# A change to a kernel

A Trainium2 kernel in raw Bass. Each change is traced through the code before it is run; then its result is given, and at the end why.

## The inputs

From the reference program:

~~~python
kernel_name = 'mk_perceiver_d1_seqx_r4_c18f9a'
~~~

The reference program's inputs, by name, type and shape:

~~~text
x: float32 [32, 64, 256]
ctx_1024: float32 [32, 1601, 256]
L0_xattn_W_Q: float32 [256, 256]
L0_xattn_b_Q: float32 [256]
L0_xattn_W_K: float32 [256, 256]
L0_xattn_b_K: float32 [256]
L0_xattn_W_V: float32 [256, 256]
L0_xattn_b_V: float32 [256]
L0_xattn_W_O: float32 [256, 256]
L0_xattn_b_O: float32 [256]
L0_attn_Win: float32 [256, 1024]
L0_attn_bin: float32 [1024]
L0_attn_Wx: float32 [512, 48]
L0_attn_bx: float32 [48]
L0_attn_Wdt: float32 [16, 512]
L0_attn_bdt: float32 [512]
L0_attn_A_log: float32 [512, 16]
L0_attn_Dp: float32 [512]
L0_attn_Wout: float32 [512, 256]
L0_attn_bout: float32 [256]
L0_ffn_router_w: float32 [8, 256]
L0_ffn_router_b: float32 [8]
L0_ffn_w1: float32 [8, 1024, 256]
L0_ffn_b1: float32 [8, 1024]
L0_ffn_w2: float32 [8, 256, 1024]
L0_ffn_b2: float32 [8, 256]
~~~

## The kernel

This version passes the check below. Parts that the changes do not touch are left out, as marked.

~~~python
import concourse.bass as bass
from concourse import mybir
from contextlib import ExitStack
F32 = mybir.dt.float32
F32R = mybir.dt.float32r
ACT = mybir.ActivationFunctionType
ALU = mybir.AluOpType
AX = mybir.AxisListType.X
P = 128
BATCH, LATENTS, DIM = 32, 64, 256
KEYS = 1601
TOK = BATCH * LATENTS
TT = TOK // P
# ... lines 14 to 19 stand in the diff
KI = INNER // P
EXPERTS, FF = 8, 1024
KF = FF // P
CHUNKS = [(0, 512), (512, 512), (1024, 512), (1536, KEYS - 1536)]
TILES = [(s, min(P, KEYS - s)) for s in range(0, KEYS, P)]
NT = len(TILES)
KEYS_EVEN = KEYS + KEYS % 2
VW = HD + 1
class Names:
    pass
def even(n):
    return n + n % 2
def column_tiles(v):
    return v.rearrange("(m p) -> p m", p=P)
def normalize_and_transpose(nc, tag, x_tok, xn, xn_T, ident, clear=None, load=None):
    with ExitStack() as ctx:
        stats = ctx.enter_context(nc.sbuf_tensor(f"{tag}_stats", [P, TT, 6], F32))
        mean_var = ctx.enter_context(nc.sbuf_tensor(f"{tag}_mean_var", [P, TT, 2], F32))
        rstd = ctx.enter_context(nc.sbuf_tensor(f"{tag}_rstd", [P, TT], F32))
        banks = [ctx.enter_context(nc.psum_tensor(f"{tag}_T{i}", [P, BANK], F32)) for i in range(8)]
        stats_ready = ctx.enter_context(nc.semaphore(f"{tag}_stats_ready"))
        var_ready = ctx.enter_context(nc.semaphore(f"{tag}_var_ready"))
        rooted = ctx.enter_context(nc.semaphore(f"{tag}_rooted"))
        inverted = ctx.enter_context(nc.semaphore(f"{tag}_inverted"))
        normed = ctx.enter_context(nc.semaphore(f"{tag}_normed"))
        transposed = ctx.enter_context(nc.semaphore(f"{tag}_transposed"))
        block = ctx.enter_context(nc.Block())
        GROUPS = 4
        GT = TT // GROUPS
        if load is not None:
# ... lines 50 to 52 left out
        if clear is not None:
# ... lines 54 to 57 left out
        def _(dve):
            def statistics(g):
# ... lines 60 to 65 left out
                nc.vector.tensor_scalar(rstd[:, g * GT:(g + 1) * GT], mean_var[:, g * GT:(g + 1) * GT, 1], EPS, None,
                                        ALU.add).then_inc(var_ready, 1)
            def normalize(g):
# ... lines 69 to 72 left out
                for t in range(g * GT, (g + 1) * GT):
                    nc.vector.tensor_scalar(xn[:, t, :], x_tok[:, t, :], mean_var[:, t, 0:1], rstd[:, t:t + 1],
                                            ALU.subtract, ALU.mult).then_inc(normed, 1)
            for g in range(GROUPS):
# ... lines 77 to 79 left out
            normalize(GROUPS - 1)
        @block.tensor
        def _(pe):
            for g in range(GROUPS):
                pe.wait_ge(normed, (g + 1) * GT)
                for k in range(KD):
                    for j in range(GT):
                        last = nc.tensor.transpose(banks[g * KD + k][:, j * P:(j + 1) * P],
                                                   xn[:, g * GT + j, k * P:(k + 1) * P], ident[:, :])
                    last.then_inc(transposed, 1)
        @block.scalar
        def _(act):
# ... lines 92 to 94 left out
            def copy(g):
                for k in range(KD):
                    act.wait_ge(transposed, g * KD + k + 1)
                    nc.scalar.copy(xn_T[:, k, g * BANK:(g + 1) * BANK], banks[g * KD + k][:, :])
            for g in range(GROUPS):
# ... lines 100 to 102 left out
            copy(GROUPS - 2)
            copy(GROUPS - 1)
def load_constants(nc, d, s):
    with ExitStack() as ctx:
        loaded = ctx.enter_context(nc.semaphore("constants_loaded"))
        filled = ctx.enter_context(nc.semaphore("constants_filled"))
# ... lines 109 to 114 left out
        def _(pool):
            nc.gpsimd.memset(s.ident[:, :], 0.0).then_inc(filled, 1)
            pool.wait_ge(filled, 1)
            nc.gpsimd.affine_select(out=s.ident[:, :], in_=s.ident[:, :], compare_op=ALU.not_equal, fill=1.0,
                                    base=0, pattern=[[-1, P]], channel_multiplier=1).then_inc(filled, 1)
def project_queries(nc, d, s, xn_T):
    with ExitStack() as ctx:
        wq = ctx.enter_context(nc.sbuf_tensor("wq", [P, KD, DIM], F32))
# ... lines 123 to 134 stand in the diff
            for dst, src in ((wq, d.W_Q), (wk, d.W_K), (wv, d.W_V)):
                sp.dma_start(dst[:, :, :], src.rearrange("(k p) n -> p k n", p=P)).then_inc(loaded, 16)
            sp.dma_start(bq[:, :], column_tiles(d.b_Q), allow_slow_non_contiguous=True).then_inc(loaded, 16)
# ... lines 138 to 151 stand in the diff
            dve.wait_ge(loaded, 80)
            nc.vector.tensor_copy(s.wk_hi[:, :, :], wk[:, :, :]).then_inc(hi_made, 1)
            nc.vector.tensor_copy(s.wv_hi[:, :, :], wv[:, :, :]).then_inc(hi_made, 1)
            dve.wait_ge(hi_made, 2)
            for lo, whole, hi in ((s.wk_lo, wk, s.wk_hi), (s.wv_lo, wv, s.wv_hi)):
                nc.vector.tensor_tensor(lo[:, :, :], whole[:, :, :], hi[:, :, :].bitcast(F32), ALU.subtract) \
# ... lines 158 to 163 stand in the diff
            n = 0
# ... lines 165 to 171 stand in the diff
                                                start=(k == 0), stop=(k == KD - 1))
                    last.then_inc(projected, 1)
                    n += 1
        @block.scalar
        def _(act):
            n = 0
# ... lines 178 to 185 stand in the diff
for c in range(len(CHUNKS)):
    for unit in [("k", m, c) for m in range(KD)] + [("v", j) for j in (2 * c, 2 * c + 1) if 2 * j < NT]:
        UNITS += [unit] + waiting[:2]
        waiting = waiting[2:]
    UNITS += waiting
    waiting = [("max", pair, c) for pair in range(HEADS // 2)]
UNITS += waiting
UNITS += [("row", m) for m in range(KD)]
WORK_BANKS = 3
NU = len(UNITS)
UNITS += [None] * (-NU % WORK_BANKS)
# ... lines 197 to 204 left out
STORE_CREDIT = 16
def attention(nc, d, s, batches=BATCH):
    with ExitStack() as ctx:
        def sb(name, shape, dt=F32):
            return ctx.enter_context(nc.sbuf_tensor(name, shape, dt))
        def sem(name):
# ... lines 211 to 221 stand in the diff
        probs = [sb(f"probs{i}", [P, HEADS * LATENTS]) for i in range(2)]
        mixed = [sb(f"mixed{i}", [P, 4 * LATENTS]) for i in range(2)]
        work = [ctx.enter_context(nc.psum_tensor(f"work{i}", [P, BANK], F32)) for i in range(WORK_BANKS)]
        scores = [ctx.enter_context(nc.psum_tensor(f"scores{i}", [P, KD * BANK], F32)) for i in range(2)]
        acc = ctx.enter_context(nc.psum_tensor("acc", [P, BANK], F32))
        ctx_loaded = [sem(f"ctx_loaded{i}") for i in range(2)]
# ... lines 228 to 230 left out
        key_hi_done = sem("key_hi_done")
        unit_evacuated = sem("unit_evacuated")
        values_copied = sem("values_copied")
        maxima_done = sem("maxima_done")
        q_masked = sem("q_masked")
# ... lines 236 to 243 left out
        NC = len(CHUNKS)
        n_v = sum(u is not None and u[0] == "v" for u in UNITS)
        pairs = (batches - 1) // 2
        def wait_evacuated(engine, b, u):
            of_engine = [i for i in range(NU) if (UNITS[i][0] == "v") == (UNITS[u][0] == "v")]
            engine.wait_ge(values_copied if UNITS[u][0] == "v" else unit_evacuated,
                           b * len(of_engine) + of_engine.index(u) + 1)
        @block.sync
        def _(sp):
            def load(b):
                for c, (start, size) in enumerate(CHUNKS):
                    g = b * NC + c
                    if not isinstance(b, int) or g >= 2:
                        sp.wait_ge(lo_split, g - 1)
                    sp.dma_start(s.ctx_whole[c % 2][:, :, 0:size],
                                 d.ctx_T[bass.ds(b, 1), :, start:start + size]
                                 .rearrange("a (k p) s -> p (a k) s", p=P)).then_inc(ctx_loaded[c % 2], 16)
            load(0)
            with sp.Fori(1, batches) as b:
                load(b)
        @block.gpsimd
        def _(pool):
            def mask_queries(b, par, tokens):
# ... lines 267 to 280 stand in the diff
                n = even(CHUNKS[c][1])
                pool.wait_ge(hi_split, b * NC + c + 1)
# ... lines 283 to 289 stand in the diff
                    for c in range(2):
                        split(b + 1, c)
            split(0, 0)
            split(0, 1)
            prepare(0, 0)
            if pairs:
# ... lines 296 to 300 left out
        def _(dve):
            def split(b, c):
                g = b * NC + c
                n = even(CHUNKS[c][1])
                dve.wait_ge(ctx_loaded[c % 2], (b * (NC // 2) + c // 2 + 1) * 16)
# ... lines 306 to 309 left out
                    .then_inc(hi_split, 1)
            def unit(b, par, u):
                kind = UNITS[u][0]
                dve.wait_ge(unit_done, b * NU + u + 1)
                bank = work[u % WORK_BANKS]
                if kind == "k":
# ... lines 316 to 325 stand in the diff
                        .then_inc(unit_evacuated, 1)
                    if u == SPREAD - 1:
                        wait_evacuated(dve, b, u)
                        nc.vector.tensor_reduce(neg_max[par][:, :], max_part[par][:, :, :], AX, ALU.max, negate=True) \
                            .then_inc(maxima_done, 1)
                else:
                    nc.vector.tensor_copy(max_all[par][:, UNITS[u][1], :], bank[:, :]).then_inc(unit_evacuated, 1)
            def prepare(b, par, units, more):
                for u in units:
                    if UNITS[u][0] != "v":
                        unit(b, par, u)
                    if u in LAST_OF_CHUNK:
                        c = LAST_OF_CHUNK.index(u) + 2
                        if c < NC:
                            split(b, c)
                        elif more:
                            split(b + 1, c - NC)
            def shift(b, par, t):
                n = b * NT + t
                rows = TILES[t][1]
                bank = scores[(par * NT + t) % 2][0:rows, :]
                dve.wait_ge(scores_ready, n + 1)
                nc.vector.tensor_tensor(bank, bank, max_all[par][0:rows, :, :].rearrange("p m n -> p (m n)"),
                                        ALU.add).then_inc(scores_shifted, 1)
# ... lines 350 to 367 left out
            attend(batches - 1, 1, False)
        @block.scalar
        def _(act):
            def unit(b, par, u):
                if UNITS[u][0] == "k":
                    _, m, c = UNITS[u]
# ... lines 374 to 381 stand in the diff
                    rows = TILES[2 * j][1]
                    act.wait_ge(unit_done, b * NU + u + 1)
                    nc.scalar.copy(
                        s.values[par][0:rows, 2 * j:2 * j + tiles, :, 0:HD],
                        work[u % WORK_BANKS][0:rows, 0:tiles * DIM].rearrange("p (t h e) -> p t h e", t=tiles, h=HEADS)) \
                        .then_inc(values_copied, 1)
            def attend(b, par, ahead):
                for t in range(NT):
                    n = b * NT + t
                    slot = (par * NT + t) % 2
                    rows = TILES[t][1]
                    act.wait_ge(scores_shifted, n + 1)
                    act.wait_ge(probs_used, n + 1)
                    nc.scalar.activation(probs[slot][0:rows, :], scores[slot][0:rows, :], ACT.Exp,
                                         scale=1.0 / HD ** 0.5).then_inc(exp_done, 1)
# ... lines 397 to 404 left out
                act.dma_start(d.mixed[bass.ds(b, 1), :, :].rearrange("a p n -> p a n"),
# ... lines 406 to 421 left out
        def _(pe):
            def unit(b, par, u):
                if UNITS[u] is None:
                    return
                kind = UNITS[u][0]
                bank = work[u % WORK_BANKS]
                if not isinstance(b, int) or b * NU + u - WORK_BANKS >= 0:
                    if u >= WORK_BANKS:
                        wait_evacuated(pe, b, u - WORK_BANKS)
                    else:
                        wait_evacuated(pe, b - 1, min(u + len(UNITS) - WORK_BANKS, NU - 1))
                if kind == "k":
                    _, m, c = UNITS[u]
                    n = even(CHUNKS[c][1])
                    if m == 0:
                        pe.wait_ge(lo_split, b * NC + c + 1)
                    cols = slice(m * P, (m + 1) * P)
                    parts = [(w, x, k) for w, x in ((s.wk_hi, ctx_hi), (s.wk_hi, ctx_lo), (s.wk_lo, ctx_hi))
                             for k in range(KD)]
                    for i, (w, x, k) in enumerate(parts):
                        last = nc.tensor.matmul(bank[:, 0:n], w[:, k, cols], x[c % 2][:, k, 0:n],
                                                start=(i == 0), stop=(i == len(parts) - 1))
                elif kind == "v":
                    j = UNITS[u][1]
                    c = j // 2
                    for i, t in enumerate(range(2 * j, min(2 * j + 2, NT))):
                        start, rows = TILES[t]
                        at = start - CHUNKS[c][0]
                        parts = [(x, w, k) for k in range(KD)
                                 for x, w in ((ctx_hi, s.wv_hi), (ctx_hi, s.wv_lo), (ctx_lo, s.wv_hi))]
                        for n, (x, w, k) in enumerate(parts):
                            last = nc.tensor.matmul(bank[0:rows, i * DIM:(i + 1) * DIM],
                                                    x[c % 2][:, k, at:at + rows], w[:, k, :],
                                                    start=(n == 0), stop=(n == len(parts) - 1))
                elif kind == "max":
                    _, pair, c = UNITS[u]
                    start, size = CHUNKS[c]
# ... lines 459 to 467 stand in the diff
                    for j in range(4):
                        last = nc.tensor.matmul(bank[:, j * P:(j + 1) * P],
                                                neg_max[par][:, 4 * m + j:4 * m + j + 1].to_broadcast([P, P]),
                                                s.ident[:, :], start=True, stop=True)
                last.then_inc(unit_done, 1)
            def score(b, par, t, m):
                start, rows = TILES[t]
                bank = scores[(par * NT + t) % 2]
                if m == 0:
# ... lines 477 to 487 stand in the diff
                rows = TILES[t][1]
                if half == 0:
                    pe.wait_ge(exp_done, b * NT + t + 1 + CREDIT)
                if half == 0 and t == 0:
                    pe.wait_ge(acc_copied, b + 1)
                    wait_evacuated(pe, b, max(u for u in range(NU) if UNITS[u][0] == "v"))
                p = probs[(par * NT + t) % 2]
                for g in range(2 * half, 2 * half + 2):
                    for j in range(4):
                        h = 4 * g + j
                        last = nc.tensor.matmul(
                            acc[32 * j:32 * j + VW, par * DIM + g * LATENTS:par * DIM + (g + 1) * LATENTS],
                            s.values[par][0:rows, t, h, :], p[0:rows, h * LATENTS:(h + 1) * LATENTS],
                            start=(t == 0 and g == 0), stop=(t == NT - 1), skip_group_check=True)
                if half == 1:
                    last.then_inc(probs_used, 1)
# ... lines 504 to 522 left out
                with pe.Fori(0, pairs) as i:
                    attend(i * 2, 0, True)
                    attend(i * 2 + 1, 1, True)
            attend(batches - 2, 0, True)
            attend(batches - 1, 1, False)
def attention_memory(nc, ctx):
# ... lines 529 to 535 stand in the diff
    s.values = [sb(f"values{i}", [P, NT, HEADS, VW]) for i in range(2)]
    return s
def attention_output(nc, d, s):
    with ExitStack() as ctx:
        def sb(name, shape, dt=F32):
            return ctx.enter_context(nc.sbuf_tensor(name, shape, dt))
        def sem(name):
            return ctx.enter_context(nc.semaphore(name))
        G = HEADS // 4
        PAIR = P // LATENTS
        CB = BANK // LATENTS
        CT = BANK // P
        mixed = sb("mixed_b", [P, BATCH, G, LATENTS])
        mixed_T = sb("mixed_T", [P, G, TOK])
        row_of = sb("row_of", [P, P, 32])
        inverse = sb("inverse", [P, G * LATENTS])
# ... lines 552 to 554 left out
        spread = [ctx.enter_context(nc.psum_tensor(f"o_spread{i}", [P, PAIR, G * LATENTS], F32)) for i in range(4)]
        outs = [ctx.enter_context(nc.psum_tensor(f"o_outs{i}", [P, BANK], F32)) for i in range(4)]
        loaded, cleared, sums_loaded = sem("o_loaded"), sem("o_cleared"), sem("o_sums_loaded")
        mixed_loaded = [sem(f"mixed_loaded{c}") for c in range(TOK // BANK)]
# ... lines 559 to 561 left out
        projected, added, bias_added = sem("o_projected"), sem("o_added"), sem("o_bias_added")
        block = ctx.enter_context(nc.Block())
        NCH = TOK // BANK
        @block.sync
        def _(sp):
            sp.dma_start(inverse[:, :], d.mixed.rearrange("b (j i) n -> b j i n", i=32)[:, :, HD, :]
                         .rearrange("b j n -> (b j) n")).then_inc(sums_loaded, 16)
            for c in range(NCH):
                batches = slice(c * CB, (c + 1) * CB)
# ... lines 571 to 573 left out
        def _(act):
            act.dma_start(bo[:, :], d.b_O.rearrange("(a n) -> a n", a=1).to_broadcast([P, DIM])).then_inc(loaded, 16)
            act.wait_ge(cleared, 2)
            for j in range(4):
                rows = slice(32 * j, 32 * j + HD)
                act.dma_start(wo[rows, :, :], d.W_O.rearrange("(g c e) n -> c e g n", c=4, e=HD)[j]) \
                    .then_inc(loaded, 16)
                act.dma_start(bv[rows, :], d.b_V.rearrange("(g c e) -> c e g", c=4, e=HD)[j],
                              allow_slow_non_contiguous=True).then_inc(loaded, 16)
            act.wait_ge(loaded, 16 * 9)
            for c in range(NCH):
                act.wait_ge(divided, CT * (c + 1))
                for g in range(G):
                    part = mixed_T[:, g, c * BANK:(c + 1) * BANK]
                    nc.scalar.activation(part, part, ACT.Identity, bias=bv[:, g:g + 1]).then_inc(biased, 1)
        @block.gpsimd
        def _(pool):
# ... lines 591 to 594 left out
            nc.gpsimd.affine_select(out=row_of[:, :, :], in_=row_of[:, :, :], compare_op=ALU.not_equal, fill=1.0,
# ... lines 596 to 602 left out
        def _(pe):
            def spread_inverses(c):
                for t in range(CT * c, CT * (c + 1)):
                    if t >= 4:
                        pe.wait_ge(divided, t - 3)
                    for i in range(PAIR):
                        b = PAIR * t + i
                        last = nc.tensor.matmul(spread[t % 4][:, i, :],
                                                row_of[:, 4 * b:4 * b + 4, :].rearrange("p j i -> p (j i)"), inverse[:, :], start=True, stop=True)
                    last.then_inc(spread_done, 1)
            def project(c):
                pe.wait_ge(biased, G * (c + 1))
                for t in range(CT * c, CT * (c + 1)):
                    if t >= 4:
                        pe.wait_ge(added, t - 3)
                    for g in range(G):
                        last = nc.tensor.matmul(outs[t % 4][:, 0:DIM], mixed_T[:, g, t * P:(t + 1) * P],
                                                wo[:, g, :], start=(g == 0), stop=(g == G - 1))
                    last.then_inc(projected, 1)
# ... lines 622 to 630 left out
        def _(dve):
# ... lines 632 to 640 left out
            def add(c):
                for t in range(CT * c, CT * (c + 1)):
                    dve.wait_ge(projected, t + 1)
# ... lines 644 to 654 left out
BC_COLS = 96
NCH = TOK // BANK
def ssm_weights(nc, ctx, s):
    def sb(name, shape):
        return ctx.enter_context(nc.sbuf_tensor(name, shape, F32))
# ... lines 660 to 662 left out
    s.ssm_loaded = ctx.enter_context(nc.semaphore("ssm_loaded"))
    s.ssm_cleared = ctx.enter_context(nc.semaphore("ssm_cleared"))
# ... lines 665 to 682 left out
def ssm_projections(nc, d, s, xn_T):
    with ExitStack() as ctx:
        def sb(name, shape, dt=F32):
            return ctx.enter_context(nc.sbuf_tensor(name, shape, dt))
        def sem(name):
            return ctx.enter_context(nc.semaphore(name))
        BANKS, RING = 8, 6
# ... lines 690 to 695 left out
        banks = [ctx.enter_context(nc.psum_tensor(f"s_bank{i}", [P, BANK], F32)) for i in range(BANKS)]
# ... lines 697 to 720 left out
        def _(pool):
            def lose(n):
                m, cols = piece(n)
                pool.wait_ge(rounded, n + 1)
                nc.gpsimd.tensor_tensor(lost[n % RING][:, :], s.delta[:, m, cols], lost[n % RING][:, :],
                                        ALU.subtract).then_inc(lost_ready, 1)
# ... lines 727 to 735 left out
        def _(pe):
            def bank(n):
# ... lines 738 to 747 left out
            def from_tokens(n, m, cols):
                out = bank(n)
                for k in range(KD):
                    last = nc.tensor.matmul(out[:, :], s.win[:, k, m * P:(m + 1) * P], xn_T[:, k, cols],
                                            start=(k == 0), stop=(k == KD - 1))
                last.then_inc(filled, 1)
            for n in range(PIECES):
                from_tokens(n, *piece(n))
            for c in range(NCH):
# ... lines 757 to 759 left out
                for k in range(KI):
                    last = nc.tensor.matmul(out[0:BC_COLS, :], s.wx[:, k, :], s.xs[:, k, cols],
                                            start=(k == 0), stop=(k == KI - 1))
                last.then_inc(filled, 1)
# ... lines 764 to 773 left out
        def _(act):
# ... lines 775 to 779 left out
            for c in range(NCH):
                act.wait_ge(filled, XP + c + 1)
                nc.scalar.activation(xp[:, c * BANK:(c + 1) * BANK], banks[(XP + c) % BANKS][0:BC_COLS, :],
                                     ACT.Identity, bias=s.bx[:, 0:1]).then_inc(xp_done, 1)
            nc.scalar.activation(s.a[:, :, :], s.a[:, :, :], ACT.Exp)
            def raw(n):
                m, cols = piece(n)
                act.wait_ge(filled, DT + n + 1)
                nc.scalar.activation(s.dtx[:, m, cols], banks[(DT + n) % BANKS][:, :], ACT.Identity,
                                     bias=s.bdt[:, m:m + 1]).then_inc(dt_raw, 1)
# ... lines 790 to 797 left out
            for n in range(PIECES):
# ... lines 799 to 802 left out
                nc.scalar.activation(log[n % RING][:, :], s.delta[:, m, cols], ACT.Ln, bias=1.0).then_inc(dt_log, 1)
            for n in range(PIECES):
# ... lines 805 to 808 left out
                nc.scalar.activation(z[n % 2][:, :], banks[(Z + n) % BANKS][:, :], ACT.Silu,
                                     bias=s.bin[:, KI + m:KI + m + 1]).then_inc(z_done, 1)
        @block.vector
        def _(dve):
# ... lines 813 to 825 left out
            for n in range(PIECES):
# ... lines 827 to 829 left out
                nc.vector.scalar_tensor_tensor(l, v, 0.0, l, ALU.max, ALU.add).then_inc(clamped, 1)
# ... lines 831 to 835 left out
                nc.vector.tensor_tensor(delta, l, lost[n % RING][:, :], ALU.add).then_inc(dt_done, 1)
def ssm_scan(nc, d, s):
    with ExitStack() as ctx:
        def sb(name, shape, dt=F32):
            return ctx.enter_context(nc.sbuf_tensor(name, shape, dt))
        def sem(name):
            return ctx.enter_context(nc.semaphore(name))
# ... lines 843 to 888 left out
        def _(act):
            act.wait_ge(a_signed, 1)
            act.wait_ge(da_cut, KI)
            for half in range(HALVES):
                def decay(n, par, r):
                    for k in range(KI):
                        at_least(act, h_done, r + k + 1 - KI)
                        nc.scalar.activation(by_batch(da[k][:, :])[:, :, 1:],
                                             by_batch(s.delta[:, k, half * HALF:(half + 1) * HALF])[:, :, 1:],
                                             ACT.Exp, scale=s.a[:, k, bass.ds(n, 1)]).then_inc(da_done, 1)
                each_state(act, half, decay)
        @block.gpsimd
        def _(pool):
            for i in range(KI):
                nc.gpsimd.memset(by_batch(da[i][:, :])[:, :, 0:1], 0.0).then_inc(da_cut, 1)
            for half in range(HALVES):
                def terms(n, par, r):
                    pool.wait_ge(bc_loaded[par], loads(half, n, par))
# ... lines 907 to 912 left out
        def _(dve):
            def scan(r, k):
# ... lines 915 to 917 left out
                nc.vector.tensor_tensor_scan(h[k][:, :], da[k][:, :], dbx[k][:, :], 0.0,
                                             ALU.mult, ALU.add).then_inc(h_done, 1)
            def times_c(half, n, par, r, k):
                if k == 0:
                    dve.wait_ge(bc_loaded[par], loads(half, n, par))
# ... lines 923 to 928 left out
            for half in range(HALVES):
# ... lines 930 to 938 left out
                for k in range(KI):
# ... lines 940 to 942 left out
                    dve.wait_ge(summed, (half + 1) * STEPS - KI + k + 1)
                    nc.vector.scalar_tensor_tensor(yk, s.xs[:, k, cols], s.dp[:, k:k + 1], y[k][:, :],
                                                   ALU.mult, ALU.add).then_inc(y_added, 1)
# ... lines 946 to 949 left out
        def _(pe):
            for half in range(HALVES):
                def add_up(n, par, r):
                    for k in range(KI):
                        pe.wait_ge(hc_done, r + k + 1)
                        if half > 0 and isinstance(n, int) and n == 0:
                            pe.wait_ge(y_added, (half - 1) * KI + k + 1)
                        for c in range(HALF // BANK):
                            cols = slice(c * BANK, (c + 1) * BANK)
                            last = nc.tensor.matmul(y[k][:, cols], s.ident[:, :], hc[k % 2][:, cols],
                                                    start=(isinstance(n, int) and n == 0),
                                                    stop=(isinstance(n, int) and n == STATE - 1))
                        last.then_inc(summed, 1)
# ... lines 963 to 967 left out
def at_least(engine, semaphore, value):
    if not isinstance(value, int) or value > 0:
        engine.wait_ge(semaphore, value)
def ssm_output(nc, s):
    with ExitStack() as ctx:
        banks = [ctx.enter_context(nc.psum_tensor(f"out_bank{i}", [P, BANK], F32)) for i in range(4)]
        projected = ctx.enter_context(nc.semaphore("out_projected"))
        added = ctx.enter_context(nc.semaphore("out_added"))
        bias_added = ctx.enter_context(nc.semaphore("out_bias_added"))
# ... lines 977 to 983 left out
        def _(pe):
            for t in range(TT):
                if t >= 4:
                    pe.wait_ge(added, t - 3)
                for k in range(KI):
                    last = nc.tensor.matmul(banks[t % 4][:, 0:DIM], s.y[:, k, t * P:(t + 1) * P], s.wout[:, k, :],
                                            start=(k == 0), stop=(k == KI - 1))
                last.then_inc(projected, 1)
        @block.vector
        def _(dve):
            for t in range(TT):
                dve.wait_ge(bias_added, t + 1)
                dve.wait_ge(projected, t + 1)
                nc.vector.tensor_tensor(s.x_tok[:, t, :], s.x_tok[:, t, :], banks[t % 4][:, 0:DIM], ALU.add) \
                    .then_inc(added, 1)
SLOTS = 256
BLOCKS = (2 * TOK + EXPERTS * (SLOTS - 1)) // SLOTS
ST = SLOTS // P
MAX_NB = TOK // SLOTS
U32 = mybir.dt.uint32
def route(nc, d, s, xn, xn_T):
    with ExitStack() as ctx:
        def sb(name, shape, dt=F32):
            return ctx.enter_context(nc.sbuf_tensor(name, shape, dt))
        def sem(name):
            return ctx.enter_context(nc.semaphore(name))
        E = EXPERTS
# ... lines 1011 to 1013 left out
        earlier = sb("earlier", [P, P])
# ... lines 1015 to 1021 left out
        before = sb("before", [P, TT, E, E])
# ... lines 1023 to 1037 left out
        bank = ctx.enter_context(nc.psum_tensor("r_bank", [P, TT * E], F32))
# ... lines 1039 to 1054 left out
        def _(sp):
            sp.dma_start(rw[:, :, :], d.router_w_T.rearrange("(k p) e -> p k e", p=P)).then_inc(loaded, 16)
            sp.dma_start(rb[:, :], d.router_b.rearrange("(a e) -> a e", a=1).to_broadcast([P, E])).then_inc(loaded, 16)
# ... lines 1058 to 1084 left out
        def _(pe):
            pe.wait_ge(loaded, 32)
            for t in range(TT):
                for k in range(KD):
                    last = nc.tensor.matmul(bank[:, t * E:(t + 1) * E], xn_T[:, k, t * P:(t + 1) * P], rw[:, k, :],
                                            start=(k == 0), stop=(k == KD - 1))
            last.then_inc(routed, 1)
# ... lines 1092 to 1101 left out
        def _(dve):
# ... lines 1103 to 1121 left out
            nc.vector.tensor_tensor(coef[:, :, :], L, over(top[:, :], te), ALU.subtract).then_inc(shifted, 1)
# ... lines 1123 to 1164 left out
def experts(nc, d, s):
    with ExitStack() as ctx:
        def sb(name, shape, dt=F32):
            return ctx.enter_context(nc.sbuf_tensor(name, shape, dt))
# ... lines 1169 to 1181 left out
        rows = [sb(f"rows{i}", [P, ST, DIM]) for i in range(2)]
# ... lines 1183 to 1188 left out
        up = [ctx.enter_context(nc.psum_tensor(f"up{i}", [P, BANK], F32)) for i in range(QUARTERS)]
        turned = ctx.enter_context(nc.psum_tensor("turned", [P, BANK], F32))
        down = [ctx.enter_context(nc.psum_tensor(f"down{i}", [P, BANK], F32)) for i in range(ST)]
# ... lines 1192 to 1276 left out
        def _(act):
# ... lines 1278 to 1284 left out
            def compute(j, par, more):
                act.wait_ge(b1_chosen, j + 1)
                for f in range(KF):
# ... lines 1288 to 1290 left out
                    nc.scalar.activation(hidden[:, f, :], up[q][:, i * SLOTS:(i + 1) * SLOTS], ACT.Gelu,
                                         bias=b1[par][:, f:f + 1]).then_inc(gelu_done, 1)
# ... lines 1293 to 1302 left out
        def _(pe):
            def turn(j, par):
                pe.wait_ge(rows_loaded[par], (j - par) * 8 + 16)
                at_least(pe, x_split, j)
                for k in range(KD):
                    for t in range(ST):
                        last = nc.tensor.transpose(turned[:, (k * ST + t) * P:(k * ST + t + 1) * P],
                                                   rows[par][:, t, k * P:(k + 1) * P], s.ident[:, :])
                last.then_inc(rows_turned, 1)
            def compute(j, par, more):
                pe.wait_ge(w1_split, j + 1)
                pe.wait_ge(x_split, j + 1)
                for f in range(KF):
# ... lines 1316 to 1321 left out
                    for n, (w, x, k) in enumerate(parts):
                        last = nc.tensor.matmul(up[q][:, i * SLOTS:(i + 1) * SLOTS], w[par][:, k, cols], x[par][:, k, :],
# ... lines 1324 to 1330 left out
                for f in range(KF):
# ... lines 1332 to 1334 left out
                    for t in range(ST):
                        for n, (h, w) in enumerate(((h_hi, w2_hi), (h_hi, w2_lo), (h_lo, w2_hi))):
                            last = nc.tensor.matmul(down[t][:, 0:DIM], h[:, f, t * P:(t + 1) * P], w[par][:, f, :],
# ... lines 1338 to 1342 left out
def combine(nc, d, s):
    with ExitStack() as ctx:
# ... lines 1345 to 1347 left out
        added = ctx.enter_context(nc.semaphore("c_added"))
# ... lines 1349 to 1373 left out
def perceiver(nc, d):
    with ExitStack() as ctx:
        x_tok = ctx.enter_context(nc.sbuf_tensor("x_tok", [P, TT, DIM], F32))
        ident = ctx.enter_context(nc.sbuf_tensor("ident", [P, P], F32))
        with ExitStack() as inner:
# ... lines 1379 to 1381 left out
            with ExitStack() as first:
                xn_T = first.enter_context(nc.sbuf_tensor("xn_T1", [P, KD, TOK], F32))
# ... lines 1384 to 1390 left out
        with ExitStack() as inner:
            def sb(name, shape):
                return inner.enter_context(nc.sbuf_tensor(name, shape, F32))
            s.a, s.dp = sb("a", [P, KI, STATE]), sb("dp", [P, KI])
            s.xs, s.delta, s.dtx = sb("xs", [P, KI, TOK]), sb("delta", [P, KI, TOK]), sb("dtx", [P, KI, TOK])
            with ExitStack() as first:
                ssm_weights(nc, first, s)
                xn_T = first.enter_context(nc.sbuf_tensor("xn_T2", [P, KD, TOK], F32))
# ... lines 1399 to 1405 left out
            s.wout = inner.enter_context(nc.sbuf_tensor("wout", [P, KI, DIM], F32))
# ... lines 1407 to 1409 left out
        with ExitStack() as inner:
# ... lines 1411 to 1413 left out
            with ExitStack() as first:
                xn = first.enter_context(nc.sbuf_tensor("xn3", [P, TT, DIM], F32))
                xn_T = first.enter_context(nc.sbuf_tensor("xn_T3", [P, KD, TOK], F32))
# ... lines 1417 to 1434 left out
def build(nc, shapes):
    def array(name):
        return nc.dram_tensor(f"in_{name}", shapes[name], F32, kind="ExternalInput").ap()
# ... lines 1438 to 1449 left out
    d.rows = nc.dram_tensor("scratch_rows", (BLOCKS * SLOTS, DIM), F32).ap()
# ... lines 1451 to 1461 left out
~~~

## The check

Each version is built for the chip and then run in the instruction-level simulator with its race detector on. The run must end, and the outputs must be finite and agree with the reference within bounds. A version can fail by a data race, a semaphore race, a deadlock, NaN or inf, wrong values, a read of memory that it has not written, or a refusal by the build. The simulator fills memory that was never written with NaN and refuses most reads of bytes that still belong to an earlier tile.

## Change 1, to the kernel above

~~~diff
--- before.py
+++ after.py
@@ -14,6 +14,13 @@
 KD = DIM // P
 HEADS, HD = 16, 16
 HPM = P // HD
+GROUPS, HPG = HEADS // 4, 4
+SIDE = HPG * HD
+GCOLS = HPG * LATENTS
+def sides(g):
+    natural = slice((g % 2) * SIDE, (g % 2 + 1) * SIDE)
+    other = slice((1 - g % 2) * SIDE, (2 - g % 2) * SIDE)
+    return natural, other
 BANK = 512
 EPS = 1e-5
 INNER, STATE, RANK = 512, 16, 16
@@ -123,12 +130,14 @@
         wk = ctx.enter_context(nc.sbuf_tensor("wk", [P, KD, DIM], F32))
         wv = ctx.enter_context(nc.sbuf_tensor("wv", [P, KD, DIM], F32))
         bq = ctx.enter_context(nc.sbuf_tensor("bq", [P, KD], F32))
+        tile_mask = ctx.enter_context(nc.sbuf_tensor("tile_mask", [P, HPM], F32))
         banks = [ctx.enter_context(nc.psum_tensor(f"q_bank{i}", [P, BANK], F32)) for i in range(4)]
         loaded = ctx.enter_context(nc.semaphore("q_loaded"))
         mask_made = ctx.enter_context(nc.semaphore("mask_made"))
         hi_made = ctx.enter_context(nc.semaphore("weights_hi_made"))
         projected = ctx.enter_context(nc.semaphore("q_projected"))
         copied = ctx.enter_context(nc.semaphore("q_copied"))
+        mirrored = ctx.enter_context(nc.semaphore("q_mirrored"))
         block = ctx.enter_context(nc.Block())
         @block.sync
         def _(sp):
@@ -138,14 +147,17 @@
             sp.dma_start(s.bk[:, :], column_tiles(d.b_K), allow_slow_non_contiguous=True).then_inc(loaded, 16)
         @block.gpsimd
         def _(pool):
-            nc.gpsimd.memset(s.head_mask[:, :], 1.0).then_inc(mask_made, 1)
+            nc.gpsimd.memset(tile_mask[:, :], 1.0).then_inc(mask_made, 1)
             pool.wait_ge(mask_made, 1)
-            nc.gpsimd.affine_select(out=s.head_mask[:, :], in_=s.head_mask[:, :], compare_op=ALU.is_ge,
+            nc.gpsimd.affine_select(out=tile_mask[:, :], in_=tile_mask[:, :], compare_op=ALU.is_ge,
                                     fill=0.0, base=0, pattern=[[-HD, HPM]], channel_multiplier=1) \
                 .then_inc(mask_made, 1)
             pool.wait_ge(mask_made, 2)
-            nc.gpsimd.affine_select(out=s.head_mask[:, :], in_=s.head_mask[:, :], compare_op=ALU.is_ge,
+            nc.gpsimd.affine_select(out=tile_mask[:, :], in_=tile_mask[:, :], compare_op=ALU.is_ge,
                                     fill=0.0, base=HD - 1, pattern=[[HD, HPM]], channel_multiplier=-1) \
+                .then_inc(mask_made, 1)
+            pool.wait_ge(mask_made, 3)
+            nc.gpsimd.tensor_tensor(s.head_mask[:, :], tile_mask[:, 0:HPG], tile_mask[:, HPG:HPM], ALU.add) \
                 .then_inc(mask_made, 1)
         @block.vector
         def _(dve):
@@ -158,6 +170,15 @@
                     .then_inc(hi_made, 1)
             for v in s.values:
                 nc.vector.memset(v[:, :, :, HD:VW], 1.0)
+            n = 0
+            for m in range(KD):
+                for c in range(TOK // BANK):
+                    dve.wait_ge(projected, n + 1)
+                    for g in (2 * m, 2 * m + 1):
+                        natural, other = sides(g)
+                        nc.vector.tensor_scalar(s.queries[other, g, c * BANK:(c + 1) * BANK], banks[n % 4][natural, :],
+                                                bq[natural, m:m + 1], None, ALU.add).then_inc(mirrored, 1)
+                    n += 1
         @block.tensor
         def _(pe):
             pe.wait_ge(loaded, 80)
@@ -165,7 +186,8 @@
             for m in range(KD):
                 for c in range(TOK // BANK):
                     if n >= 4:
-                        pe.wait_ge(copied, n - 3)
+                        pe.wait_ge(copied, 2 * (n - 3))
+                        pe.wait_ge(mirrored, 2 * (n - 3))
                     for k in range(KD):
                         last = nc.tensor.matmul(banks[n % 4][:, :], wq[:, k, m * P:(m + 1) * P],
                                                 xn_T[:, k, c * BANK:(c + 1) * BANK],
@@ -178,8 +200,10 @@
             for m in range(KD):
                 for c in range(TOK // BANK):
                     act.wait_ge(projected, n + 1)
-                    nc.scalar.activation(s.q_T[:, m, c * BANK:(c + 1) * BANK], banks[n % 4][:, :], ACT.Identity,
-                                         bias=bq[:, m:m + 1]).then_inc(copied, 1)
+                    for g in (2 * m, 2 * m + 1):
+                        natural, other = sides(g)
+                        nc.scalar.activation(s.queries[natural, g, c * BANK:(c + 1) * BANK], banks[n % 4][natural, :],
+                                             ACT.Identity, bias=bq[natural, m:m + 1]).then_inc(copied, 1)
                     n += 1
 UNITS = []
 waiting = []
@@ -211,11 +235,10 @@
             return ctx.enter_context(nc.semaphore(name))
         ctx_hi = [sb(f"ctx_hi{i}", [P, KD, BANK], F32R) for i in range(2)]
         ctx_lo = [sb(f"ctx_lo{i}", [P, KD, BANK], F32R) for i in range(2)]
-        k_hi = [sb(f"k_hi{i}", [P, KD, KEYS_EVEN], F32R) for i in range(2)]
-        k_lo = [sb(f"k_lo{i}", [P, KD, KEYS_EVEN], F32R) for i in range(2)]
-        q_whole = sb("q_whole", [P, KD, HPM * LATENTS])
-        q_hi = [sb(f"q_hi{i}", [P, KD, HPM * LATENTS], F32R) for i in range(2)]
-        q_lo = [sb(f"q_lo{i}", [P, KD, HPM * LATENTS], F32R) for i in range(2)]
+        keys = [sb(f"keys{i}", [P, GROUPS, KEYS_EVEN], F32R) for i in range(2)]
+        q_whole = sb("q_whole", [P, GROUPS, GCOLS])
+        q_hi = [sb(f"q_hi{i}", [P, GROUPS, GCOLS], F32R) for i in range(2)]
+        q_lo = [sb(f"q_lo{i}", [P, GROUPS, GCOLS], F32R) for i in range(2)]
         max_part = [sb(f"max_part{i}", [P, HEADS // 2, len(CHUNKS)]) for i in range(2)]
         neg_max = [sb(f"neg_max{i}", [P, HEADS // 2]) for i in range(2)]
         max_all = [sb(f"max_all{i}", [P, KD, BANK]) for i in range(2)]
@@ -267,14 +290,16 @@
                 if not isinstance(b, int) or b >= 1:
                     pool.wait_ge(probs_used, (b - 1) * NT + CREDIT)
                     pool.wait_ge(q_split, b)
-                for m in range(KD):
-                    q = tokens[:, m, :].rearrange("p (a l) -> p a l", a=1).to_broadcast([P, HPM, LATENTS])
-                    mask = s.head_mask[:, :].rearrange("p (h a) -> p h a", a=1).to_broadcast([P, HPM, LATENTS])
-                    nc.gpsimd.tensor_tensor(q_whole[:, m, :].rearrange("p (h l) -> p h l", h=HPM), q, mask,
+                for half in range(2):
+                    two = slice(2 * half, 2 * half + 2)
+                    shape = [P, 2, HPG, LATENTS]
+                    q = tokens[:, two, :].rearrange("p g (a l) -> p g a l", a=1).to_broadcast(shape)
+                    mask = s.head_mask[:, :].rearrange("p (b h a) -> p b h a", b=1, a=1).to_broadcast(shape)
+                    nc.gpsimd.tensor_tensor(q_whole[:, two, :].rearrange("p g (h l) -> p g h l", h=HPG), q, mask,
                                             ALU.mult).then_inc(q_masked, 1)
-                    nc.gpsimd.tensor_tensor(q_hi[par][:, m, :].rearrange("p (h l) -> p h l", h=HPM), q, mask,
+                    nc.gpsimd.tensor_tensor(q_hi[par][:, two, :].rearrange("p g (h l) -> p g h l", h=HPG), q, mask,
                                             ALU.mult).then_inc(q_masked, 1)
-                pool.wait_ge(q_masked, (b + 1) * 2 * KD)
+                pool.wait_ge(q_masked, (b + 1) * 4)
                 nc.gpsimd.tensor_tensor(q_lo[par][:, :, :], q_whole[:, :, :], q_hi[par][:, :, :].bitcast(F32),
                                         ALU.subtract).then_inc(q_split, 1)
             def split(b, c):
@@ -283,7 +308,7 @@
                 nc.gpsimd.tensor_tensor(ctx_lo[c % 2][:, :, 0:n], s.ctx_whole[c % 2][:, :, 0:n],
                                         ctx_hi[c % 2][:, :, 0:n].bitcast(F32), ALU.subtract).then_inc(lo_split, 1)
             def prepare(b, par, more=True):
-                mask_queries(b, par, s.q_T[:, :, bass.ds(b * LATENTS, LATENTS)])
+                mask_queries(b, par, s.queries[:, :, bass.ds(b * LATENTS, LATENTS)])
                 for c in range(2, NC):
                     split(b, c)
                 if more:
@@ -316,10 +341,14 @@
                     _, m, c = UNITS[u]
                     start, size = CHUNKS[c]
                     n = even(size)
-                    dve.wait_ge(key_hi_done, b * KD * NC + c * KD + m + 1)
-                    nc.vector.scalar_tensor_tensor(k_lo[par][:, m, start:start + n], bank[:, 0:n], s.bk[:, m:m + 1],
-                                                   k_hi[par][:, m, start:start + n].bitcast(F32),
-                                                   ALU.add, ALU.subtract).then_inc(unit_evacuated, 1)
+                    for g in (2 * m, 2 * m + 1):
+                        natural, other = sides(g)
+                        dve.wait_ge(key_hi_done, b * GROUPS * NC + c * GROUPS + g + 1)
+                        low = nc.vector.scalar_tensor_tensor(
+                            keys[par][other, g, start:start + n], bank[natural, 0:n], s.bk[natural, m:m + 1],
+                            keys[par][natural, g, start:start + n].bitcast(F32), ALU.add, ALU.subtract)
+                        if g % 2 == 1:
+                            low.then_inc(unit_evacuated, 1)
                 elif kind == "max":
                     _, pair, c = UNITS[u]
                     nc.vector.reduce_max(max_part[par][:, pair, c:c + 1], bank[:, 0:CHUNKS[c][1]], AX) \
@@ -374,8 +403,10 @@
                     start, size = CHUNKS[c]
                     n = even(size)
                     act.wait_ge(unit_done, b * NU + u + 1)
-                    nc.scalar.activation(k_hi[par][:, m, start:start + n], work[u % WORK_BANKS][:, 0:n],
-                                         ACT.Identity, bias=s.bk[:, m:m + 1]).then_inc(key_hi_done, 1)
+                    for g in (2 * m, 2 * m + 1):
+                        natural, other = sides(g)
+                        nc.scalar.activation(keys[par][natural, g, start:start + n], work[u % WORK_BANKS][natural, 0:n],
+                                             ACT.Identity, bias=s.bk[natural, m:m + 1]).then_inc(key_hi_done, 1)
                 elif UNITS[u][0] == "v":
                     j = UNITS[u][1]
                     tiles = min(2, NT - 2 * j)
@@ -459,9 +490,9 @@
                     if pair == 0:
                         pe.wait_ge(q_split, b + 1)
                         wait_evacuated(pe, b, UNITS.index(("k", KD - 1, c)))
-                    m, at = pair // 4, (pair % 4) * P
-                    last = nc.tensor.matmul(bank[:, 0:even(size)], q_hi[par][:, m, at:at + P],
-                                            k_hi[par][:, m, start:start + even(size)], start=True, stop=True)
+                    g, at = pair // 2, (pair % 2) * P
+                    last = nc.tensor.matmul(bank[:, 0:even(size)], q_hi[par][:, g, at:at + P],
+                                            keys[par][:, g, start:start + even(size)], start=True, stop=True)
                 else:
                     m = UNITS[u][1]
                     pe.wait_ge(maxima_done, b + 1)
@@ -477,11 +508,11 @@
                     pe.wait_ge(exp_done, b * NT + t + 1)
                     if t == 0:
                         wait_evacuated(pe, b, UNITS.index(("k", KD - 1, NC - 1)))
-                cols = slice(m * BANK, (m + 1) * BANK)
-                keys = slice(start, start + rows)
-                for i, (k, q) in enumerate(((k_hi, q_hi), (k_hi, q_lo), (k_lo, q_hi))):
-                    last = nc.tensor.matmul(bank[0:rows, cols], k[par][:, m, keys], q[par][:, m, :],
-                                            start=(i == 0), stop=(i == 2))
+                for g in (2 * m, 2 * m + 1):
+                    for q in (q_hi, q_lo):
+                        last = nc.tensor.matmul(bank[0:rows, g * GCOLS:(g + 1) * GCOLS],
+                                                keys[par][:, g, start:start + rows], q[par][:, g, :],
+                                                start=(q is q_hi), stop=(q is q_lo))
                 if m == KD - 1:
                     last.then_inc(scores_ready, 1)
             def mix(b, par, t, half):
@@ -529,7 +560,7 @@
     def sb(name, shape, dt=F32):
         return ctx.enter_context(nc.sbuf_tensor(name, shape, dt))
     s = Names()
-    s.q_T, s.head_mask, s.bk = sb("q_T", [P, KD, TOK]), sb("head_mask", [P, HPM]), sb("bk", [P, KD])
+    s.queries, s.head_mask, s.bk = sb("queries", [P, GROUPS, TOK]), sb("head_mask", [P, HPG]), sb("bk", [P, KD])
     s.wk_hi, s.wk_lo = sb("wk_hi", [P, KD, DIM], F32R), sb("wk_lo", [P, KD, DIM], F32R)
     s.wv_hi, s.wv_lo = sb("wv_hi", [P, KD, DIM], F32R), sb("wv_lo", [P, KD, DIM], F32R)
     s.ctx_whole = [sb(f"ctx_whole{i}", [P, KD, BANK]) for i in range(2)]
~~~

### Trace

1. The diff, hunk by hunk.
 - Constants: GROUPS=4, HPG=4, SIDE=64, GCOLS=256; `sides(g)` gives two 64-partition halves.
 - `project_queries`: new `tile_mask` [P,8] and semaphore `mirrored`; the mask is folded to `head_mask` [P,4].
 - DVE gets a loop that reads `banks[n % 4][natural, :]` and writes `s.queries[other, g]`.
 - PE waits on `copied` and `mirrored` at 2*(n-3); ACT writes `s.queries[natural, g]`.
 - `attention`: `keys` replaces `k_hi`/`k_lo`; the q tensors become [P,4,256].
 - `mask_queries`: two halves with 4-D views, wait of (b+1)*4; `prepare` slices `s.queries`.
 - DVE k unit: two `scalar_tensor_tensor`, hi read from `natural`, lo written to `other`; ACT k unit: two activations.
 - Max and score matmuls read `keys`; scores use two matmuls per group.
 - `attention_memory`: `queries` is [P,4,2048], `head_mask` [P,4].

2. Mask. After both `affine_select` calls, `tile_mask[p, h]` is 1 where 16h <= p <= 16h+15. Is the fold right on both sides? Partition 70 has a one at column 4, which adds into column 0; partition 6 has a one at column 0. Thus `head_mask[p, h]` is 1 where (p mod 64)//16 = h, which suits natural and mirrored copies alike. The sum waits `mask_made` at 3, met only after the second select, so other Q7 cores' work is done too.

3. Queries written. For g=0, natural is 0-63 and other 64-127; for g=1 the reverse. ACT fills `natural` and DVE `other` in every group, so all 128 partitions of all four groups hold data. Do the writes overlap? They take opposite partition halves at the same g. DVE reads `bq` after its own `dve.wait_ge(loaded, 80)`, which is all five loads. Starts at 0 and 64 with 64 partitions keep dim 0 stepping one row; the Trainium skill's VectorE page treats input and output in different quadrants as a held instruction, not an illegal one.

4. Bank reuse. n runs 0 to 7. At n=4 PE waits `copied` 2 and `mirrored` 2, both increments of bank 0's readers; at n=7 it waits 8 and 8, which covers n=3. PE's overwrite is closed against both engines.

5. The readers of that bank against each other. ACT does `act.wait_ge(projected, n + 1)` and then reads `banks[n % 4][natural, :]`. DVE does `dve.wait_ge(projected, n + 1)` and reads the same slice. At n=0 both wake on `projected` 1 and both read partitions 0-63 of bank 0, then 64-127. Does anything order them? DVE waits neither `copied` nor any ACT semaphore, and ACT never waits `mirrored`. DVE may arrive late at n=0 because of the weight split and memsets, yet nothing requires it, and at later n it can keep pace with ACT. The Trainium skill's page "PSUM — Partial Sum Buffer" says two different engines on one bank and quadrant at once raise a collision, ScalarE read with VectorE read included, and wrong data may be returned. This pair stays open.

6. Key units. For chunk c, m=0, ACT increments `key_hi_done` for g=0 and g=1. DVE waits b*16 + c*4 + g + 1: at b=0, c=0, values 1 and 2; m=1 takes 3 and 4; c=3, m=1, g=3 gives 16. These match four groups times four chunks. While DVE reads partitions 0-63 of the work bank, ACT may read 64-127 of it; the same page says different quadrants of a bank run clean. DVE's g=1 read follows ACT's g=1 increment. That place closes.

7. DVE operands. Input PSUM `bank[natural]`, scalar `s.bk[natural]` and SBUF `keys[natural]` share a start partition, so the compiler's quadrant comparison is met. Output `keys[other]` lies apart from ACT's side. Only the odd group increments `unit_evacuated`; the VectorE queue is strict FIFO, and the second operation starts in other quadrants, so by the skill's held rule it starts after the first has finished. The increment covers both.

8. Max. pair 0 uses g=0, columns 0-127; pair 7 uses g=3, columns 128-255, heads 14 and 15, the old order. It now reads lo as well, and `wait_evacuated(pe, b, UNITS.index(("k", KD - 1, c)))` waits for the lo write of m=1, with m=0 earlier in order.

9. Scores. For g the contraction adds hi on natural and lo on other, times `q_hi` then `q_lo`: hi*q_hi + lo*q_hi + hi*q_lo + lo*q_lo, the former three products and a small extra. Columns g*256 are head 4g's place. In one bank, group 2m is stopped before 2m+1 starts, so clearing bits loses no open sum. The last tile has 65 rows at columns 1536-1600 of 1602.

10. `mask_queries`. Each half issues two increments, giving four per batch; at b=1 the wait is 8. The views have three free dims, [2,4,64], with zero steps for broadcast; GpSimd handles only SBUF here.

11. Space. `keys` takes 2*4*1602*4 = 51264 bytes, equal to the removed four; q sizes are equal at 4096 each. `queries` adds 16384. The printed attention tensors with `x_tok`, `ident`, values and weights come to about 201 KB in decimal units, against about 212,800 bytes usable. No refusal shows.

12. Forecast. Arithmetic, counts, coverage and space hold. The remaining fault is step 5: unordered ACT and DVE reads of the same query bank and quadrants. It hinges on whether the detector counts two reads as a bank conflict, which the chip does; a bank conflict is the expected first failure, with a pass possible if only pairs including a write are flagged.

Verdict before the run: it fails with a data race (chance of passing: 42 in 100).

### Result

The version failed with a data race.

~~~text
PsumBankConflict: PSUM bank conflict (core 0): Activation READ(q_bank0) and the earlier DVE READ(q_bank0) both use PSUM bank 0, partitions 0-31, and nothing orders them: the earlier instruction is DVE instruction #63 and engine Activation is only synchronized with DVE instructions through #56.
Prior Instruction I-255 : DVE TensorScalarPtr wait:S[q_projected]>=1 out=[dt.float32@queries_set+524288:[[8192, 64], [1, 512]]] in=[dt.float32@q_bank0_set:[[512, 64], [1, 512]], dt.float32@bq_set:[[2, 64], [1, 1]]] op0=AluOpType.add reverse0=False op1=AluOpType.bypass reverse1=False apply_transpose=False is_tensor_scalar_addr=False is_scalar_tensor_tensor=False is_tensor_tensor_scan=False negate_second_output=False  update:S[q_mirrored]++1
Current Instruction I-308 : ACT Activation wait:S[q_projected]>=1 out=[dt.float32@queries_set:[[8192, 64], [1, 512]]] in=[dt.float32@q_bank0_set:[[512, 64], [1, 512]], dt.float32@bq_set:[[2, 64], [1, 1]], 1, 0] func=ActivationFunctionType.Identity  update:S[q_copied]++1
~~~

## Trying a fix

Step 5 found this: DVE I-255 and Activation I-308 both wake on q_projected at 1 and read q_bank0, partitions 0-31 included. DVE must wait for copied instead: ACT takes two reads per bank, so 2 * (n + 1). Key units already have key_hi_done.

~~~diff
--- before.py
+++ after.py
@@ -174,5 +174,5 @@
             for m in range(KD):
                 for c in range(TOK // BANK):
-                    dve.wait_ge(projected, n + 1)
+                    dve.wait_ge(copied, 2 * (n + 1))
                     for g in (2 * m, 2 * m + 1):
                         natural, other = sides(g)
~~~

Both ACT reads of bank n finish before DVE reads it, and they themselves followed projected, so PE's write stays ordered. PE still waits for both readers before reuse; ACT never waits on mirrored directly, and PE needs it only four banks back, so no cycle forms. No space is added. The remaining risk is a hidden fault in attention, where the keys share one tensor and two engines touch different quadrants of a work bank. Chance of passing: 85 in 100.

The patched version passed the check.

The passing run confirms that the reported pair is ordered; the patched version was not run on a chip. The patch cures the fault with more order than needed: `2 * n + g % 2 + 1` would do for each half, so DVE's even-half read gives up its overlap with ACT's odd-half read. "DVE must wait for copied" is too strong: ACT waiting on `mirrored` would order the reads too. No other printed place needs mending.

## Why change 1 failed

The rule comes from the message and from the Trainium skill's PSUM page: two engines on one bank and quadrant must be ordered, two reads included. In the kernel before the change ACT alone read these banks.

The fault matters on a chip too: the page measured `PSUM_COLLISION` and mostly wrong read data for overlapping ScalarE and VectorE reads. Whether the two reads overlap in a given execute of this kernel was not measured.

The trace in hindsight. The forecast of the first run was right, and by the real cause. Step 5 decided it, and steps 4 and 6 hold beside it. One side remark in step 3 is false: the VectorE page's held rule compares an operand's start quadrant with that of the last instruction that read or wrote the same memory, not an instruction's input with its own output, so the lines do not become held merely by reading one half and writing the other; nothing in the forecast rests on it. Recounts agree: `2 * (n - 3)` gives 2 at n = 4 and 8 at n = 7, `key_hi_done` reaches 16 at c = 3, g = 3, and `keys` takes 51264 bytes, as the four removed tensors did. The message settles step 12's doubt: two reads are flagged as a bank conflict. The patched version's pass shows no second failure behind the first. Step 11's total recounts to 201240 bytes from the printed shapes, small tensors included; tensors on lines left out are not in it.

To carry over. When a change gives a second engine its own read of a PSUM bank, check that the two reads are ordered wherever they share a quadrant, by a wait of one reader on the other or through a chain of waits; a wait of both on the producer alone does not order them. Here the key units had it through `key_hi_done`, and the query loop did not.
